# A change to a kernel

A Trainium2 kernel in Tile. Each change is traced through the code before it is run; then its result is given, and at the end why.

## The inputs

From the reference program:

~~~python
kernel_name = 'mk_gnn_preln_d1_gnn_r8_954763'
_drawn_inputs = setup_inputs
def setup_inputs(seed: int=0):
    np.random.seed(seed)
    _w = jnp.asarray
    def _rec_inputs():
        import jax
        import jax.numpy as jnp
        _gk = jax.random.key(seed)
        x = -0.000202 + 1 * jax.random.normal(jax.random.fold_in(_gk, 1), (12500, 128), jnp.float32)
        src = jax.random.randint(jax.random.fold_in(_gk, 2), (400000,), 0, 12500, jnp.int32)
        dst = jax.random.randint(jax.random.fold_in(_gk, 3), (400000,), 0, 12500, jnp.int32)
        _o = jnp.argsort(dst, stable=True)
        src = src[_o]
        dst = dst[_o]
        return (x, src, dst)
    x, src, dst = _rec_inputs()
    def _L0_gnn_setup():
        import jax, jax.numpy as jnp
        import numpy as np
        N_NODES = 6250
        N_EDGES = 100000
        DIM = 128
        BN_EPS = 1e-05
        key = jax.random.key(seed)
        ks = jax.random.split(key, 12)
        d = DIM
        s = 1.0 / np.sqrt(d)
        x = jax.random.normal(ks[0], (N_NODES, d), dtype=jnp.float32)
        edge_index = jax.random.randint(ks[1], (2, N_EDGES), 0, N_NODES, dtype=jnp.int64)
        W_msg = jax.random.uniform(ks[2], (d, d), jnp.float32, -s, s)
        b_msg = jax.random.uniform(ks[3], (d,), jnp.float32, -s, s)
        sa = 1.0 / np.sqrt(2 * d)
        W_att = jax.random.uniform(ks[4], (2 * d, 1), jnp.float32, -sa, sa)
        b_att = jax.random.uniform(ks[5], (1,), jnp.float32, -sa, sa)
        W_ih = jax.random.uniform(ks[6], (3 * d, d), jnp.float32, -s, s)
        b_ih = jax.random.uniform(ks[7], (3 * d,), jnp.float32, -s, s)
        W_hh = jax.random.uniform(ks[8], (3 * d, d), jnp.float32, -s, s)
        b_hh = jax.random.uniform(ks[9], (3 * d,), jnp.float32, -s, s)
        gamma = jnp.ones((d,), jnp.float32)
        beta = jnp.zeros((d,), jnp.float32)
        return {'x': x, 'edge_index': edge_index, 'W_msg': W_msg, 'b_msg': b_msg, 'W_att': W_att, 'b_att': b_att, 'W_ih': W_ih, 'b_ih': b_ih, 'W_hh': W_hh, 'b_hh': b_hh, 'gamma': gamma, 'beta': beta}
    _L0_gnn_all = _L0_gnn_setup()
    _L0_gnn_in = {k: v for k, v in _L0_gnn_all.items() if k in ('W_msg', 'b_msg', 'W_att', 'b_att', 'W_ih', 'b_ih', 'W_hh', 'b_hh', 'gamma', 'beta')}
    del _L0_gnn_all
    return {'x': x, 'src': src, 'dst': dst, 'L0_gnn_W_msg': _L0_gnn_in['W_msg'], 'L0_gnn_b_msg': _L0_gnn_in['b_msg'], 'L0_gnn_W_att': _L0_gnn_in['W_att'], 'L0_gnn_b_att': _L0_gnn_in['b_att'], 'L0_gnn_W_ih': _L0_gnn_in['W_ih'], 'L0_gnn_b_ih': _L0_gnn_in['b_ih'], 'L0_gnn_W_hh': _L0_gnn_in['W_hh'], 'L0_gnn_b_hh': _L0_gnn_in['b_hh'], 'L0_gnn_gamma': _L0_gnn_in['gamma'], 'L0_gnn_beta': _L0_gnn_in['beta']}
def setup_inputs(seed=0):
    import zlib
    import numpy as np
    out = dict(_drawn_inputs(seed))
    spreads = {'L0_gnn_gamma': (1.0, 0.2), 'L0_gnn_beta': (0.0, 0.1)}
    factors = {'L0_gnn_b_ih': 4.688, 'L0_gnn_b_hh': 4.889}
    for name, (base, spread) in spreads.items():
        noise = np.random.default_rng([zlib.crc32(name.encode()), seed]).standard_normal(out[name].shape)
        drawn = base * np.exp(spread * noise) if base else spread * noise
        out[name] = jnp.asarray(drawn.astype(out[name].dtype))
    for name, factor in factors.items():
        out[name] = (out[name] * factor).astype(out[name].dtype)
    return out
~~~

## The kernel

This version passes the check below.

~~~python
from contextlib import ExitStack
import concourse.bass as bass
import concourse.tile as tile
from concourse import mybir
from concourse._compat import with_exitstack
F32 = mybir.dt.float32
BF16 = mybir.dt.bfloat16
I32 = mybir.dt.int32
AF = mybir.ActivationFunctionType
OP = mybir.AluOpType
PSUM = bass.MemoryType.PSUM
DRAM = bass.MemoryType.DRAM
N = 12500
D = 128
E = 400000
P = 128
NB = -(-N // P)
NBF = N // P
REM = N - NBF * P
NCH = E // P
G = 512
NG = -(-N // G)
TW = 130
LN_EPS = 1e-5
BN_EPS = 1e-5
PER = N // NCH
XB = 44
D0 = XB * P
SL = 64
NT0 = -(-(P // PER * XB + 47) // P)
GW = G - 92
NS = XB // 4 + -(-(N - D0) // GW)
W = 92
C0 = (D0 - W // 2) // PER
T0 = C0 // P
NT = NCH // P
RT = NCH - NT * P
HH = NB // 2
NSTEP = 8
LAG = 2
K4 = 4
NC4 = -(-(NCH - C0) // K4) * K4
XAHEAD = 4
AHEAD = 8
HOT = [(-13 + 7 * i // 2) // 2 for i in range(NSTEP)]
CAHEAD = 1
EARLY = 80
def win0(c):
    return min(max(PER * c + 2 - W // 2, D0), N - W)
def rows(ap, offset, dims):
    return bass.AP(tensor=ap.tensor, offset=ap.offset + offset, ap=dims)
@with_exitstack
def gnn_kernel(ctx: ExitStack, tc: tile.TileContext, x, src, dst, w_msg, b_msg, w_att, b_att,
               w_ih, b_ih, w_hh, b_hh, gamma, beta, pairs, out):
    nc = tc.nc
    const = ctx.enter_context(tc.tile_pool(name="const", bufs=1))
    dram = ctx.enter_context(tc.tile_pool(name="dram", bufs=1, space=DRAM))
    table = dram.tile([N, TW], F32, name="table")
    hTd = dram.tile([P, N], F32, name="hTd")
    hnd = dram.tile([P, N], F32, name="hnd")
    lhd = dram.tile([P, XB * 2 * SL], BF16, name="lhd")
    aggd = dram.tile([N + P, D], F32, name="aggd")
    jp = const.tile([P, P], I32, name="jp")
    nc.gpsimd.iota(jp, pattern=[[1, P]], base=0, channel_multiplier=-1)
    ident = const.tile([P, P], F32, name="ident")
    nc.vector.tensor_scalar(ident, jp, 0.0, None, op0=OP.is_equal)
    iw = const.tile([P, W, 2], BF16, name="iw")
    nc.gpsimd.iota(iw, pattern=[[1, W], [0, 2]], base=0, channel_multiplier=0,
                   allow_small_or_imprecise_dtypes=True)
    ilo = const.tile([P, P, 2], BF16, name="ilo")
    nc.gpsimd.iota(ilo, pattern=[[1, P], [0, 2]], base=1, channel_multiplier=0,
                   allow_small_or_imprecise_dtypes=True)
    ihi = const.tile([P, NB, 2], BF16, name="ihi")
    nc.gpsimd.iota(ihi, pattern=[[P, NB], [0, 2]], base=0, channel_multiplier=0,
                   allow_small_or_imprecise_dtypes=True)
    wcat = const.tile([P, TW], F32, name="wcat")
    bcat = const.tile([P, TW], F32, name="bcat")
    nc.vector.memset(bcat, 0.0)
    onec = const.tile([P, 1], F32, name="onec")
    nc.vector.memset(onec, 1.0)
    epsc = const.tile([P, 1], F32, name="epsc")
    nc.vector.memset(epsc, LN_EPS)
    nc.scalar.dma_start(wcat[:, 0:D], w_msg)
    nc.scalar.dma_start(wcat[:, D:D + 1], w_att[0:D, :])
    nc.scalar.dma_start(wcat[:, D + 1:D + 2], w_att[D:2 * D, :])
    nc.scalar.dma_start(bcat[:, 0:D], rows(b_msg, 0, [[0, P], [1, D]]))
    nc.scalar.dma_start(bcat[:, D:D + 1], rows(b_att, 0, [[0, P], [1, 1]]))
    wa2 = const.tile([P, P], F32, name="wa2")
    nc.vector.tensor_copy(wa2, wcat[:, D + 1:D + 2].to_broadcast([P, P]))
    braw = const.tile([P, 6], F32, name="braw")
    gb = const.tile([P, 2], F32, name="gb")
    brz = const.tile([P, 2], F32, name="brz")
    wT = const.tile([P, 6, P], F32, name="wT")
    stats = const.tile([P, NS, 6], F32, name="stats")
    NCNT = XB // 4 + 1
    cnt = const.tile([P, NCNT], F32, name="cnt")
    okay = const.tile([1, 1], I32, name="okay")
    tab = const.tile([P, NB, TW], F32, name="tab")
    dloc = const.tile([P, NC4], BF16, name="dloc")
    sidx = const.tile([P, NCH - C0], I32, name="sidx")
    def group(g):
        return g * G, min(G, N - g * G)
    def span(g):
        if g < XB // 4:
            return group(g)
        n0 = D0 + (g - XB // 4) * GW
        return n0, min(GW, N - n0)
    def blocks(n):
        return [(j, min(P, n - j * P)) for j in range(-(-n // P))]
    with tc.tile_pool(name="edges", bufs=1) as ep, tc.tile_pool(name="ell", bufs=4) as lp4, \
            tc.tile_pool(name="eps", bufs=2, space=PSUM) as eps, \
            tc.tile_pool(name="ln", bufs=4) as lp, \
            tc.tile_pool(name="lps", bufs=3, space=PSUM) as lps:
        first = tc.high_priority()
        first.__enter__()
        smp = ep.tile([P, NT0], I32, name="smp")
        with nc.allow_non_contiguous_dma(reason="one in 128"):
            nc.sync.dma_start(smp, rows(dst, 0, [[P, P], [P * P, NT0]]))
        smf = ep.tile([P, NT0], F32, name="smf")
        nc.vector.tensor_copy(smf, smp)
        sbc = ep.tile([P, NT0 * P], F32, name="sbc")
        for t0 in range(0, NT0, 4):
            ps = eps.tile([P, 4 * P], F32, name="ps")
            n = min(4, NT0 - t0)
            for t in range(n):
                nc.tensor.matmul(ps[:, t * P:(t + 1) * P],
                                 smf[:, t0 + t:t0 + t + 1].to_broadcast([P, P]), ident,
                                 start=True, stop=True)
            nc.scalar.copy(sbc[:, t0 * P:(t0 + n) * P], ps[:, :n * P])
        pcol = ep.tile([P, XB], F32, name="pcol")
        nc.gpsimd.iota(pcol, pattern=[[P, XB]], base=0, channel_multiplier=1,
                       allow_small_or_imprecise_dtypes=True)
        ones = ep.tile([P, P], F32, name="ones")
        nc.vector.memset(ones, 1.0)
        rowf = ep.tile([P, XB], F32, name="rowf")
        rowi = ep.tile([P, XB], I32, name="rowi")
        offf = ep.tile([P, XB], F32, name="offf")
        offi = ep.tile([P, XB], I32, name="offi")
        base = ep.tile([P, XB], F32, name="base")
        nc.gpsimd.iota(base, pattern=[[P // PER, XB]], base=-16, channel_multiplier=0,
                       allow_small_or_imprecise_dtypes=True)
        nc.vector.tensor_scalar(base, base, -1.0, None, op0=OP.max)
        QS = XB // 4
        rts = {}
        def edge_rows(i):
            q = slice(i * QS, i * QS + QS)
            for b in range(q.start, q.stop):
                k0, k1 = max(32 * b - 15, 0), 32 * b + 47
                junk = lp4.tile([P, P], F32, name="junk")
                nc.vector.scalar_tensor_tensor(junk[:, :k1 - k0], sbc[:, k0:k1], pcol[:, b:b + 1],
                                               ones[:, :k1 - k0], op0=OP.is_lt, op1=OP.mult,
                                               accum_out=rowf[:, b:b + 1])
            nc.vector.tensor_add(rowf[:, q], rowf[:, q], base[:, q])
            nc.vector.tensor_scalar(rowf[:, q], rowf[:, q], 0.0, None, op0=OP.max)
            nc.vector.tensor_copy(rowi[:, q], rowf[:, q])
            for b in range(q.start, q.stop):
                rts[b] = lp4.tile([P, P], I32, name="rt", bufs=XB)
                nc.gpsimd.indirect_dma_start(
                    out=rts[b], out_offset=None, in_=dst.rearrange("(r c) -> r c", c=P),
                    in_offset=bass.IndirectOffsetOnAxis(ap=rowi[:, b:b + 1], axis=0))
        def offsets(i):
            q = slice(i * QS, i * QS + QS)
            for b in range(q.start, q.stop):
                junk = lp4.tile([P, P], F32, name="junk")
                nc.vector.scalar_tensor_tensor(junk, rts[b], pcol[:, b:b + 1], ones,
                                               op0=OP.is_lt, op1=OP.mult,
                                               accum_out=offf[:, b:b + 1])
            nc.vector.scalar_tensor_tensor(offf[:, q], rowf[:, q], float(P), offf[:, q],
                                           op0=OP.mult, op1=OP.add)
            nc.vector.tensor_scalar(offf[:, q], offf[:, q], float(E - SL), 2.0,
                                    op0=OP.min, op1=OP.mult)
            nc.vector.tensor_copy(offi[:, q], offf[:, q])
        for i in range(4):
            edge_rows(i)
        first.__exit__(None, None, None)
        stack = ep.tile([P, SL], F32, name="stack")
        nc.vector.tensor_add(stack, ident[:, 0:SL], ident[:, SL:P])
        diag = []
        for i in range(2):
            t = ep.tile([P, 4, 2, P], F32, name=f"diag{i}")
            nc.vector.memset(t, 0.0)
            diag.append(t)
        raws = {}
        def edge_slots(i):
            raws[i] = lp4.tile([P, 4, SL, 2], I32, name="raw", bufs=XB // 4)
            for j in range(4):
                nc.gpsimd.indirect_dma_start(
                    out=raws[i][:, j, :, :].rearrange("p s t -> p (s t)"), out_offset=None,
                    in_=pairs,
                    in_offset=bass.IndirectOffsetOnAxis(ap=offi[:, 4 * i + j:4 * i + j + 1], axis=0))
        def parts(i):
            raw, dg, b0 = raws[i], diag[i % 2], 4 * i
            hit = lp4.tile([P, 4, SL], F32, name="hit")
            nc.vector.scalar_tensor_tensor(
                hit, raw[:, :, :, 1], 0.0, pcol[:, b0:b0 + 4, None].to_broadcast([P, 4, SL]),
                op0=OP.add, op1=OP.is_equal, accum_out=cnt[:, i:i + 1])
            lo = lp4.tile([P, 4, SL], I32, name="lo")
            nc.vector.tensor_scalar(lo, raw[:, :, :, 0], P - 1, None, op0=OP.bitwise_and)
            for h in range(2):
                r = slice(h * SL, (h + 1) * SL)
                nc.vector.scalar_tensor_tensor(dg[r, :, 0, r], lo[r], 1.0, hit[r],
                                               op0=OP.add, op1=OP.mult)
                nc.vector.tensor_sub(dg[r, :, 1, r], raw[r, :, :, 0], lo[r])
            ps = eps.tile([P, 4 * P], F32, name="ps")
            for j in range(8):
                nc.tensor.matmul(ps[:, j * SL:(j + 1) * SL], dg[:, j // 2, j % 2, :], stack,
                                 start=True, stop=True)
            lh = lp4.tile([P, 4 * P], BF16, name="lhw")
            nc.scalar.copy(lh, ps)
            nc.scalar.dma_start(lhd[:, b0 * P:b0 * P + 4 * P], lh)
        nc.vector.memset(tab[:, NBF, :], 0.0)
        xts = {}
        def load_x(g):
            n0, n = group(g)
            full = n // P
            xts[g] = lp.tile([P, 4, D], F32, name="xt", bufs=XAHEAD + 2)
            nc.sync.dma_start(xts[g][:, 0:full, :],
                              x[n0:n0 + full * P, :].rearrange("(t p) d -> p t d", p=P))
            if n % P:
                nc.sync.dma_start(xts[g][:n % P, full, :], x[n0 + full * P:n0 + n, :])
        for g in range(XAHEAD):
            load_x(g)
        def moments(g):
            if g + XAHEAD < NG:
                load_x(g + XAHEAD)
            mv = lp.tile([P, 4, 2], F32, name="mv")
            for j, k in blocks(group(g)[1]):
                st = lp.tile([P, 6], F32, name="st")
                nc.vector.bn_stats(st[:k], xts[g][:k, j, :])
                nc.vector.bn_aggr(mv[:k, j, :], st[:k])
            yield
            n0, n = group(g)
            bl = blocks(n)
            nb, full = len(bl), n // P
            rstd = lp.tile([P, 4, 1], F32, name="rstd")
            nmr = lp.tile([P, 4, 1], F32, name="nmr")
            for j0, j1, k in ((0, full, P), (full, nb, n % P)):
                if j0 == j1:
                    continue
                r = rstd[:k, j0:j1, :]
                nc.scalar.activation(r, mv[:k, j0:j1, 1:2], AF.Sqrt, bias=epsc[:k])
                nc.vector.reciprocal(r, r)
                nc.vector.scalar_tensor_tensor(nmr[:k, j0:j1, :], mv[:k, j0:j1, 0:1], -1.0, r,
                                               op0=OP.mult, op1=OP.mult)
            yield
            ht = lp.tile([P, 4, D], F32, name="ht")
            pt = lps.tile([P, G], F32, name="pt")
            for j, k in bl:
                nc.scalar.activation(ht[:k, j, :], xts[g][:k, j, :], AF.Relu,
                                     bias=nmr[:k, j, :], scale=rstd[:k, j, :])
                nc.tensor.transpose(pt[:, j * P:j * P + k], ht[:k, j, :], ident[:k, :k])
            yield
            hT = lp.tile([P, G], F32, name="hT")
            nc.scalar.copy(hT[:, :n], pt[:, :n])
            nc.sync.dma_start(hTd[:, n0:n0 + n], hT[:, :n])
            b0 = n0 // P
            for j0 in range(0, nb, 2):
                pm = lps.tile([P, 2, TW], F32, name="pm")
                for j, k in bl[j0:j0 + 2]:
                    nc.tensor.matmul(pm[:k, j - j0, :], hT[:, j * P:j * P + k], wcat,
                                     start=True, stop=True)
                ks = [k for _, k in bl[j0:j0 + 2]]
                if len(set(ks)) == 1:
                    nc.vector.tensor_add(tab[:ks[0], b0 + j0:b0 + j0 + len(ks), :],
                                         pm[:ks[0], :len(ks), :],
                                         bcat[:ks[0], None, :].to_broadcast([ks[0], len(ks), TW]))
                else:
                    for j, k in bl[j0:j0 + 2]:
                        nc.vector.tensor_add(tab[:k, b0 + j, :], pm[:k, j - j0, :], bcat[:k, :])
            nc.sync.dma_start(table[n0:n0 + full * P, :].rearrange("(t p) d -> p t d", p=P),
                              tab[:, b0:b0 + full, :])
            if n % P:
                nc.sync.dma_start(table[n0 + full * P:n0 + n, :], tab[:n % P, b0 + full, :])
        live = []
        def table_rows(g):
            for t in live:
                next(t, None)
            if g < NG:
                live.append(moments(g))
                next(live[-1])
            if len(live) > 4 or g >= NG:
                live[:] = live[1:]
        due = {}
        for i in range(4):
            due.setdefault(4 + 4 * i, []).append((offsets, i))
        for i in range(XB // 4):
            due.setdefault(4 + 4 * min(-(-(4 * i + 4) // QS) - 1, 3), []).append((edge_slots, i))
            due.setdefault(17 + i, []).append((parts, i))
        for g in range(max(NG + 4, 17 + XB // 4)):
            table_rows(g)
            for f, i in due.get(g, ()):
                f(i)
        w0 = ep.tile([P, NCH - C0], F32, name="w0")
        nc.gpsimd.iota(w0, pattern=[[PER, NCH - C0]], base=PER * C0 + 2 - W // 2,
                       channel_multiplier=0, allow_small_or_imprecise_dtypes=True)
        nc.vector.tensor_scalar(w0, w0, float(D0), float(N - W), op0=OP.max, op1=OP.min)
        if NC4 > NCH - C0:
            nc.vector.memset(dloc[:, NCH - C0:NC4], -1.0)
        for name, e in (("s", src), ("d", dst)):
            nt = NT - T0
            raw = ep.tile([P, nt + 1, P], I32, name="raw_e")
            nc.sync.dma_start(raw[:, 0:nt, :], rows(e, T0 * P * P, [[P, P], [P * P, nt], [1, P]]))
            nc.sync.dma_start(raw[:RT, nt, :], rows(e, NT * P * P, [[P, RT], [1, P]]))
            f = ep.tile([P, nt + 1, P], F32, name="f_e")
            nc.vector.tensor_copy(f[:, 0:nt, :], raw[:, 0:nt, :])
            nc.vector.tensor_copy(f[:RT, nt, :], raw[:RT, nt, :])
            for t0 in range(0, nt + 1, 4):
                ps = eps.tile([P, 4 * P], F32, name="ps")
                n = 0
                for t in range(t0, min(t0 + 4, nt + 1)):
                    k = P if t < nt else RT
                    nc.tensor.transpose(ps[:, n:n + k], f[:k, t, :], ident[:k, :k])
                    n += k
                c = (T0 + t0) * P - C0
                o = max(0, -c)
                cs = slice(c + o, c + n)
                if name == "s":
                    nc.vector.tensor_copy(sidx[:, cs], ps[:, o:n])
                else:
                    nc.vector.tensor_sub(dloc[:, cs], ps[:, o:n], w0[:, cs])
        ge = ep.tile([P, NCH - C0], F32, name="ge")
        dl = dloc[:, 0:NCH - C0]
        nc.vector.tensor_scalar(ge, dl, 0.0, None, op0=OP.is_ge)
        nc.vector.scalar_tensor_tensor(w0, dl, float(W), ge, op0=OP.is_lt, op1=OP.mult,
                                       accum_out=cnt[:, NCNT - 1:NCNT])
        tot = ep.tile([P, 1], F32, name="tot")
        nc.vector.tensor_reduce(tot, cnt, axis=mybir.AxisListType.X, op=OP.add)
        pc = eps.tile([P, 4 * P], F32, name="ps")
        nc.tensor.matmul(pc[0:1, 0:1], tot, onec, start=True, stop=True)
        nc.vector.tensor_copy(okay, pc[0:1, 0:1])
        wraw = ep.tile([P, 6, D], F32, name="wraw")
        nc.scalar.dma_start(wraw[:, 0:3, :], w_ih.rearrange("(g p) d -> p g d", p=P))
        nc.scalar.dma_start(wraw[:, 3:6, :], w_hh.rearrange("(g p) d -> p g d", p=P))
        with nc.allow_non_contiguous_dma(reason="a few vectors"):
            nc.scalar.dma_start(braw[:, 0:3], b_ih.rearrange("(g p) -> p g", p=P))
            nc.scalar.dma_start(braw[:, 3:6], b_hh.rearrange("(g p) -> p g", p=P))
            nc.scalar.dma_start(gb[:, 0:1], rows(gamma, 0, [[1, P], [1, 1]]))
            nc.scalar.dma_start(gb[:, 1:2], rows(beta, 0, [[1, P], [1, 1]]))
        nc.vector.tensor_add(brz, braw[:, 0:2], braw[:, 3:5])
        for i in range(6):
            t = eps.tile([P, 4 * P], F32, name="ps")
            nc.tensor.transpose(t[:, :P], wraw[:, i, :], ident)
            nc.vector.tensor_copy(wT[:, i, :], t[:, :P])
    def gru_steps(pool, psum, tag, g, agg, keep=None):
        n0, n = span(g)
        h = pool.tile([P, G], F32, name="gh")[:, :n]
        nc.sync.dma_start(h, hTd[:, n0:n0 + n])
        def gate(wi, wh):
            ps = psum.tile([P, G], F32, name="gp", tag=tag)[:, :n]
            if wh is not None:
                nc.tensor.matmul(ps, wT[:, wh, :], h, start=True, stop=wi is None)
            if wi is not None:
                nc.tensor.matmul(ps, wT[:, wi, :], agg, start=wh is None, stop=True)
            return ps
        r = pool.tile([P, G], F32, name="r")[:, :n]
        z = pool.tile([P, G], F32, name="z")[:, :n]
        nc.scalar.activation(r, gate(0, 3), AF.Sigmoid, bias=brz[:, 0:1])
        yield
        nc.vector.scalar_tensor_tensor(r, gate(None, 5), braw[:, 5:6], r, op0=OP.add, op1=OP.mult)
        yield
        nc.vector.tensor_add(r, gate(2, None), r)
        nc.scalar.activation(r, r, AF.Tanh, bias=braw[:, 2:3])
        yield
        nc.scalar.activation(z, gate(1, 4), AF.Sigmoid, bias=brz[:, 1:2])
        yield
        nc.vector.tensor_sub(h, h, r)
        nc.vector.tensor_mul(h, h, z)
        hn = h if keep is None else keep[:, n0:n0 + n]
        nc.vector.tensor_add(hn, h, r)
        nc.vector.bn_stats(stats[:, g, :], hn)
        if keep is None:
            nc.sync.dma_start(hnd[:, n0:n0 + n], hn)
    def gru(*args):
        for _ in gru_steps(*args):
            pass
    def load_rows(t, g):
        n0, n = group(g)
        full = n // P
        nc.sync.dma_start(t[:, 0:full, :],
                          x[n0:n0 + full * P, :].rearrange("(t p) d -> p t d", p=P))
        if n % P:
            nc.sync.dma_start(t[:n % P, full, :], x[n0 + full * P:n0 + n, :])
    def affine(pool):
        mv = pool.tile([P, 2], F32, name="bmv", bufs=1)
        nc.vector.bn_aggr(mv, stats)
        a = pool.tile([P, 2], F32, name="ba", bufs=1)
        nc.vector.tensor_scalar(a[:, 0:1], mv[:, 1:2], BN_EPS, None, op0=OP.add)
        nc.scalar.activation(a[:, 0:1], a[:, 0:1], AF.Sqrt)
        nc.vector.reciprocal(a[:, 0:1], a[:, 0:1])
        nc.vector.tensor_mul(a[:, 0:1], a[:, 0:1], gb[:, 0:1])
        nc.vector.tensor_mul(a[:, 1:2], mv[:, 0:1], a[:, 0:1])
        nc.vector.tensor_sub(a[:, 1:2], gb[:, 1:2], a[:, 1:2])
        return a
    def finish(psum, g, a, y, xr):
        n0, n = group(g)
        full = n // P
        if g % 3 == 2:
            nc.vector.tensor_scalar(y, y, a[:, 0:1], a[:, 1:2], op0=OP.mult, op1=OP.add)
        else:
            nc.scalar.activation(y, y, AF.Identity, bias=a[:, 1:2], scale=a[:, 0:1])
        pt = psum.tile([P, 4, P], F32, name="py")
        for j, k in blocks(n):
            nc.tensor.transpose(pt[:k, j, :], y[:, j * P:j * P + k], ident)
        nc.vector.tensor_add(xr[:, 0:full, :], pt[:, 0:full, :], xr[:, 0:full, :])
        eng = nc.sync if g % 2 else nc.scalar
        eng.dma_start(out[n0:n0 + full * P, :].rearrange("(t p) d -> p t d", p=P), xr[:, 0:full, :])
        if n % P:
            k = n % P
            nc.vector.tensor_add(xr[:k, full, :], pt[:k, full, :], xr[:k, full, :])
            eng.dma_start(out[n0 + full * P:n0 + n, :], xr[:k, full, :])
    with tc.tile_pool(name="main", bufs=1) as mp, tc.tile_pool(name="gath", bufs=16) as gp, \
            tc.tile_pool(name="gps", bufs=1, space=PSUM) as gps, \
            tc.tile_pool(name="aps", bufs=1, space=PSUM) as aps:
        def counted(hp, op, cps, mps):
            bufs = [hp.tile([P, HH, P], F32, name=f"att{i}") for i in range(3)]
            a2 = acc = agg = lh = None
            hot = {}
            cnts = {}
            nxt = (0, 0)
            off = NSTEP + LAG
            for s in range(2 * XB * NSTEP + 2 * off):
                k, t = divmod(s, NSTEP)
                b, h = divmod(k, 2)
                if b < XB:
                    if (b % 4, h, t) == (0, 0, 0):
                        hb = mp.tile([P, G], F32, name="hb")
                        nc.sync.dma_start(hb, hTd[:, b * P:b * P + G])
                        a2 = mps.tile([P, G], F32, name="a2d")
                        nc.tensor.matmul(a2, wa2, hb, start=True, stop=True)
                    o = b % 4 * P
                    for i in range(HH * t // NSTEP, HH * (t + 1) // NSTEP):
                        j = h * HH + i
                        nc.scalar.activation(bufs[k % 3][:, i, :], a2[:, o:o + P], AF.Sigmoid,
                                             bias=tab[:, j, D:D + 1])
                while nxt[0] < XB and off - CAHEAD + nxt[0] * 2 * NSTEP + HOT[nxt[1]] <= s:
                    b, i = nxt
                    if (b % 4, i) == (0, 0):
                        lh = mp.tile([P, 4, 2, SL], BF16, name="lh", bufs=2)
                        nc.sync.dma_start(lh, lhd[:, b * P:b * P + 4 * P])
                    ol = op.tile([P, 4, P, 2], BF16, name="ol")
                    oh = op.tile([P, 4, NB, 2], BF16, name="oh")
                    for o, io, j, n in ((ol, ilo, 0, P), (oh, ihi, 1, NB)):
                        nc.vector.tensor_tensor(
                            o, io[:, None, :, :].to_broadcast([P, 4, n, 2]),
                            lh[:, b % 4, j, 8 * i:8 * i + 8].rearrange("p (a o f) -> p a o f", a=4, o=1)
                            .to_broadcast([P, 4, n, 2]), op=OP.is_equal)
                    hot[b, i] = ol, oh
                    nxt = (b, i + 1) if i < NSTEP - 1 else (b + 1, 0)
                k, t = divmod(s - off + CAHEAD, NSTEP)
                b, h = divmod(k, 2)
                if 0 <= b < XB:
                    ol, oh = hot[b, t]
                    for e in range(2):
                        r = slice(e * SL, e * SL + SL)
                        c = cps.tile([P, 8, HH], F32, name="c", tag="ring")
                        for j in range(8):
                            u, f = divmod(j, 2)
                            nc.tensor.matmul(c[:, j, :], ol[r, u, :, f],
                                             oh[r, u, h * HH:(h + 1) * HH, f], start=True, stop=True)
                        cnts[k, t, e] = c
                k, t = divmod(s - off, NSTEP)
                for e in range(2):
                    if (k, t, e) in cnts:
                        c = cnts.pop((k, t, e))
                        d0 = e * SL + t * 8
                        av = bufs[k % 3][:, :, d0:d0 + 8]
                        nc.vector.tensor_mul(av, c.rearrange("p f s -> p s f"), av)
                k, t = divmod(s - 2 * off, NSTEP)
                b, h = divmod(k, 2)
                if b >= 0:
                    if (h, t) == (0, 0):
                        acc = mps.tile([P, P], F32, name="dacc")
                    n = NSTEP - 1 if h == 0 else NSTEP
                    u = t - NSTEP + n
                    for i in range(max(HH * u // n, 0), max(HH * (u + 1) // n, 0)):
                        j = h * HH + i
                        nc.tensor.matmul(acc, tab[:, j, 0:D], bufs[k % 3][:, i, :],
                                         start=j == 0, stop=j == NB - 1)
                    if (h, t) == (1, NSTEP - 1):
                        o = b % 4 * P
                        if o == 0:
                            agg = mp.tile([P, G], F32, name="aggc")
                        nc.vector.tensor_copy(agg[:, o:o + P], acc)
                        if o + P == G:
                            todo.append(gru_steps(mp, cps, "ring", b // 4, agg))
                yield
        fin = {}
        todo = []
        gts = {}
        def gather(c):
            gts[c] = gp.tile([P, TW], F32, name="gt")
            nc.gpsimd.indirect_dma_start(
                out=gts[c], out_offset=None, in_=table,
                in_offset=bass.IndirectOffsetOnAxis(ap=sidx[:, c - C0:c - C0 + 1], axis=0))
        def gathered(cps):
            for c in range(C0, C0 + AHEAD):
                gather(c)
            home = {c: min((win0(c) - D0) // GW, NS - XB // 4 - 1) for c in range(C0, NCH)}
            acc = before = None
            a2, s = None, -G
            for c0 in range(C0, NCH, K4):
                cs = range(c0, min(c0 + K4, NCH))
                oh = gp.tile([P, K4 // 2, W, 2], BF16, name="oh4", bufs=2)
                nc.vector.tensor_tensor(
                    oh, iw[:, None, :, :].to_broadcast([P, K4 // 2, W, 2]),
                    dloc[:, c0 - C0:c0 - C0 + K4].rearrange("p (a o f) -> p a o f", a=K4 // 2, o=1)
                    .to_broadcast([P, K4 // 2, W, 2]), op=OP.is_equal)
                sg = gp.tile([P, K4, W], F32, name="sg", bufs=3)
                for c in cs:
                    if c + AHEAD < NCH:
                        gather(c + AHEAD)
                    v = win0(c)
                    if v + W > s + G:
                        s = v
                        n = min(G, N - s)
                        hw = mp.tile([P, G], F32, name="hw")
                        nc.sync.dma_start(hw[:, :n], hTd[:, s:s + n])
                        a2 = aps.tile([P, G], F32, name="a2g")
                        nc.tensor.matmul(a2[:, :n], wa2, hw[:, :n], start=True, stop=True)
                    nc.scalar.activation(sg[:, c - c0, :], a2[:, v - s:v - s + W], AF.Sigmoid,
                                         bias=gts[c][:, D:D + 1])
                    if c == cs[-1]:
                        m = len(cs)
                        if m == K4:
                            nc.vector.tensor_mul(
                                sg.rearrange("p (a f) w -> p a f w", f=2),
                                oh.rearrange("p a w f -> p a f w"),
                                sg.rearrange("p (a f) w -> p a f w", f=2))
                        else:
                            for i in range(m):
                                nc.vector.tensor_mul(sg[:, i, :], oh[:, i // 2, :, i % 2], sg[:, i, :])
                    yield
                for c in cs:
                    gt = gts.pop(c)
                    v = win0(c)
                    g = home[c]
                    o = v - D0 - g * GW
                    first, end = g != home.get(c - 1), g != home.get(c + 1)
                    if first:
                        acc = gps.tile([P, G], F32, name="acc")
                    nc.tensor.matmul(acc[:, o:o + W], gt[:, 0:D], sg[:, c - c0, :],
                                     start=first, stop=end, skip_group_check=True)
                    if end:
                        m = o + W
                        ag = mp.tile([P, G], F32, name="agg", bufs=2)
                        nc.vector.tensor_copy(ag[:, :m], acc[:, :m])
                        if before is not None:
                            k = before[1] - GW
                            nc.vector.tensor_add(ag[:, :k], ag[:, :k], before[0][:, GW:GW + k])
                        before = ag, m
                        g += XB // 4
                        n = span(g)[1]
                        if fin:
                            todo.append(gru_steps(mp, fin["ps"], "gp", g, ag[:, :n], fin["hn"]))
                        else:
                            todo.append(gru_steps(mp, cps, "ring", g, ag[:, :n]))
                            fin_from[0] = g + 1
        def work():
            if todo and next(todo[0], todo) is todo:
                todo.pop(0)
        fin_from = [XB // 4]
        with tc.tile_pool(name="half", bufs=1) as hp, tc.tile_pool(name="hot", bufs=9) as op, \
                tc.tile_pool(name="cps", bufs=4, space=PSUM) as cps, \
                tc.tile_pool(name="mps", bufs=1, space=PSUM) as mps:
            na = 2 * XB * NSTEP + 2 * (NSTEP + LAG)
            nb = NCH - C0 - EARLY
            cn, gs = counted(hp, op, cps, mps), gathered(cps)
            done = 0
            for i in range(nb):
                next(gs)
                work()
                while done < na * (i + 1) // nb:
                    next(cn)
                    done += 1
            while todo:
                work()
        with tc.tile_pool(name="fin", bufs=1) as fp, tc.tile_pool(name="fps", bufs=2, space=PSUM) as fps:
            fin["hn"] = fp.tile([P, N], F32, name="hn")
            fin["ps"] = fps
            xs = fp.tile([P, NB, D], F32, name="xs")
            for g in range(fin_from[0]):
                n0, n = span(g)
                nc.sync.dma_start(fin["hn"][:, n0:n0 + n], hnd[:, n0:n0 + n])
            for g in range(NG):
                load_rows(xs[:, 4 * g:min(4 * g + 4, NB), :], g)
            for _ in gs:
                work()
            while todo:
                work()
            a = affine(fp)
            for g in range(NG):
                n0, n = group(g)
                finish(fps, g, a, fin["hn"][:, n0:n0 + n], xs[:, 4 * g:min(4 * g + 4, NB), :])
    rv = nc.values_load(okay[0:1, 0:1], min_val=0, max_val=E)
    with tc.If(rv < E):
        with tc.tile_pool(name="sl", bufs=2) as sp, \
                tc.tile_pool(name="slp", bufs=1, space=PSUM) as sps:
            zero = sp.tile([P, D], F32, name="zero", bufs=1)
            nc.vector.memset(zero, 0.0)
            for r0 in range(0, N + P, P):
                k = min(P, N + P - r0)
                nc.sync.dma_start(aggd[r0:r0 + k, :], zero[:k])
            before = sp.tile([P, P], F32, name="before", bufs=1)
            nc.vector.tensor_scalar(before, jp, 0.0, None, op0=OP.is_lt)
            dump = sp.tile([P, 1], F32, name="dump", bufs=1)
            nc.gpsimd.iota(dump, pattern=[[0, 1]], base=N, channel_multiplier=1,
                           allow_small_or_imprecise_dtypes=True)
            with tc.For_i(0, E, P) as e0:
                si = sp.tile([P, 1], I32, name="si")
                di = sp.tile([P, 1], I32, name="di")
                with nc.allow_non_contiguous_dma(reason="one index per partition"):
                    nc.sync.dma_start(si, src[bass.ds(e0, P)].rearrange("(p o) -> p o", o=1))
                    nc.sync.dma_start(di, dst[bass.ds(e0, P)].rearrange("(p o) -> p o", o=1))
                gs = sp.tile([P, TW], F32, name="gs")
                gd = sp.tile([P, TW], F32, name="gd")
                ga = sp.tile([P, D], F32, name="ga")
                for t, tab, i in ((gs, table, si), (gd, table, di), (ga, aggd, di)):
                    nc.gpsimd.indirect_dma_start(
                        out=t, out_offset=None, in_=tab,
                        in_offset=bass.IndirectOffsetOnAxis(ap=i[:, 0:1], axis=0))
                att = sp.tile([P, 1], F32, name="att")
                nc.scalar.activation(att, gs[:, D:D + 1], AF.Sigmoid, bias=gd[:, D + 1:D + 2])
                nc.vector.tensor_scalar(gs[:, 0:D], gs[:, 0:D], att, None, op0=OP.mult)
                df = sp.tile([P, 1], F32, name="df")
                nc.vector.tensor_copy(df, di)
                db = sp.tile([P, P], F32, name="db")
                nc.vector.tensor_copy(db, df.to_broadcast([P, P]))
                pd = sps.tile([P, P], F32, name="pd")
                nc.tensor.transpose(pd, db, ident)
                eq = sp.tile([P, P], F32, name="eq")
                nc.vector.tensor_scalar(eq, pd, df, None, op0=OP.is_equal)
                pm = sps.tile([P, D], F32, name="pms")
                nc.tensor.matmul(pm, eq, gs[:, 0:D], start=True, stop=True)
                nc.vector.tensor_add(ga, pm, ga)
                nf = sp.tile([P, 1], F32, name="nf")
                nc.vector.scalar_tensor_tensor(db, eq, 1.0, before, op0=OP.mult, op1=OP.mult,
                                               accum_out=nf)
                dd = sp.tile([P, 1], F32, name="ddi")
                nc.vector.tensor_scalar(nf, nf, 1.0, None, op0=OP.min)
                nc.vector.tensor_sub(dd, dump, df)
                nc.vector.tensor_mul(dd, dd, nf)
                wi = sp.tile([P, 1], I32, name="wi")
                nc.vector.tensor_add(wi, dd, df)
                nc.gpsimd.indirect_dma_start(
                    out=aggd, out_offset=bass.IndirectOffsetOnAxis(ap=wi[:, 0:1], axis=0),
                    in_=ga, in_offset=None)
        with tc.tile_pool(name="sg", bufs=2) as sp, \
                tc.tile_pool(name="sgp", bufs=1, space=PSUM) as sps:
            for g in range(NS):
                n0, n = span(g)
                at = sp.tile([P, 4, D], F32, name="at")
                pt = sps.tile([P, G], F32, name="ptr")
                for j, k in blocks(n):
                    nc.sync.dma_start(at[:k, j, :], aggd[n0 + j * P:n0 + j * P + k, :])
                    nc.tensor.transpose(pt[:, j * P:j * P + k], at[:k, j, :], ident[:k, :k])
                agg = sp.tile([P, G], F32, name="agg2")
                nc.vector.tensor_copy(agg[:, :n], pt[:, :n])
                gru(sp, sps, "gp", g, agg[:, :n])
            a = affine(sp)
            for g in range(NG):
                n0, n = group(g)
                y = sp.tile([P, G], F32, name="y")
                nc.sync.dma_start(y[:, :n], hnd[:, n0:n0 + n])
                xr = sp.tile([P, 4, D], F32, name="xr")
                load_rows(xr, g)
                finish(sps, g, a, y[:, :n], xr)
_INS = ["x", "src", "dst", "L0_gnn_W_msg", "L0_gnn_b_msg", "L0_gnn_W_att", "L0_gnn_b_att", "L0_gnn_W_ih",
        "L0_gnn_b_ih", "L0_gnn_W_hh", "L0_gnn_b_hh", "L0_gnn_gamma", "L0_gnn_beta"]
def kernel(**inputs):
    import numpy as _np
    import concourse.bacc as _bacc
    import concourse.tile as _tile
    from concourse.bass_utils import run_bass_kernel_spmd as _run
    nc = _bacc.Bacc("TRN2", target_bir_lowering=False, num_devices=1)
    arrays, args = {}, []
    for name in _INS:
        a = _np.ascontiguousarray(inputs[name])
        arrays[f"in_{name}"] = a
        args.append(nc.dram_tensor(f"in_{name}", a.shape, mybir.dt.from_np(a.dtype), kind="ExternalInput").ap())
    pairs = _np.ascontiguousarray(_np.stack([inputs["src"], inputs["dst"]], axis=-1).reshape(-1, 1))
    arrays["in_pairs"] = pairs
    args.append(nc.dram_tensor("in_pairs", pairs.shape, mybir.dt.from_np(pairs.dtype), kind="ExternalInput").ap())
    args.append(nc.dram_tensor("out_0", (N, D), F32, kind="ExternalOutput").ap())
    with _tile.TileContext(nc) as tc:
        gnn_kernel(tc, *args)
    r = _run(nc, [arrays], core_ids=[0])
    return r.results[0]["out_0"]
~~~

## The check

Each version is built for the chip and then run in the instruction-level simulator with its race detector on. The run must end, and the outputs must be finite and agree with the reference within bounds. A version can fail by a data race, a semaphore race, a deadlock, NaN or inf, wrong values, a read of memory that it has not written, or a refusal by the build. The simulator fills memory that was never written with NaN and refuses most reads of bytes that still belong to an earlier tile. Tile gives a tile its slot at its first write; tiles of one tag take their slots in the order in which the code first writes them, while other ready work may be reordered; a deadlock over slots is found when the kernel is built. The race detector takes semaphore waits and drains, with what follows from them, as order. Queue order serves between TensorE's matmuls and transposes, except in the row-tile case below; on another engine it does not order a compute instruction's write after an earlier compute instruction's read, whatever the distance. It also counts as data races, when nothing orders them, two engines on one PSUM bank and 32-partition quadrant, reads included; two matmuls from different row tiles of one tiling mode into one bank and quadrant; and two Pool instructions in which different Q7 cores both read or both write the same 16 partitions, the cores being counted from each operand's start partition. A wait on an engine's compute instruction covers its earlier compute instructions. Most reads of SBUF or PSUM bytes last written under another tensor's name are refused, padding included.

## Change 1, to the kernel above

~~~diff
--- before.py
+++ after.py
@@ -107,6 +107,7 @@
         return n0, min(GW, N - n0)
     def blocks(n):
         return [(j, min(P, n - j * P)) for j in range(-(-n // P))]
+    gp = ctx.enter_context(tc.tile_pool(name="gath", bufs=16))
     with tc.tile_pool(name="edges", bufs=1) as ep, tc.tile_pool(name="ell", bufs=4) as lp4, \
             tc.tile_pool(name="eps", bufs=2, space=PSUM) as eps, \
             tc.tile_pool(name="ln", bufs=4) as lp, \
@@ -280,23 +281,14 @@
                 next(live[-1])
             if len(live) > 4 or g >= NG:
                 live[:] = live[1:]
-        due = {}
-        for i in range(4):
-            due.setdefault(4 + 4 * i, []).append((offsets, i))
-        for i in range(XB // 4):
-            due.setdefault(4 + 4 * min(-(-(4 * i + 4) // QS) - 1, 3), []).append((edge_slots, i))
-            due.setdefault(17 + i, []).append((parts, i))
-        for g in range(max(NG + 4, 17 + XB // 4)):
-            table_rows(g)
-            for f, i in due.get(g, ()):
-                f(i)
         w0 = ep.tile([P, NCH - C0], F32, name="w0")
         nc.gpsimd.iota(w0, pattern=[[PER, NCH - C0]], base=PER * C0 + 2 - W // 2,
                        channel_multiplier=0, allow_small_or_imprecise_dtypes=True)
         nc.vector.tensor_scalar(w0, w0, float(D0), float(N - W), op0=OP.max, op1=OP.min)
         if NC4 > NCH - C0:
             nc.vector.memset(dloc[:, NCH - C0:NC4], -1.0)
-        for name, e in (("s", src), ("d", dst)):
+        def columns(name):
+            e = src if name == "s" else dst
             nt = NT - T0
             raw = ep.tile([P, nt + 1, P], I32, name="raw_e")
             nc.sync.dma_start(raw[:, 0:nt, :], rows(e, T0 * P * P, [[P, P], [P * P, nt], [1, P]]))
@@ -318,6 +310,33 @@
                     nc.vector.tensor_copy(sidx[:, cs], ps[:, o:n])
                 else:
                     nc.vector.tensor_sub(dloc[:, cs], ps[:, o:n], w0[:, cs])
+        def gru_weights(_):
+            wraw = ep.tile([P, 6, D], F32, name="wraw")
+            nc.scalar.dma_start(wraw[:, 0:3, :], w_ih.rearrange("(g p) d -> p g d", p=P))
+            nc.scalar.dma_start(wraw[:, 3:6, :], w_hh.rearrange("(g p) d -> p g d", p=P))
+            with nc.allow_non_contiguous_dma(reason="a few vectors"):
+                nc.scalar.dma_start(braw[:, 0:3], b_ih.rearrange("(g p) -> p g", p=P))
+                nc.scalar.dma_start(braw[:, 3:6], b_hh.rearrange("(g p) -> p g", p=P))
+                nc.scalar.dma_start(gb[:, 0:1], rows(gamma, 0, [[1, P], [1, 1]]))
+                nc.scalar.dma_start(gb[:, 1:2], rows(beta, 0, [[1, P], [1, 1]]))
+            nc.vector.tensor_add(brz, braw[:, 0:2], braw[:, 3:5])
+            for i in range(6):
+                t = eps.tile([P, 4 * P], F32, name="ps")
+                nc.tensor.transpose(t[:, :P], wraw[:, i, :], ident)
+                nc.vector.tensor_copy(wT[:, i, :], t[:, :P])
+        due = {}
+        for i in range(4):
+            due.setdefault(4 + 4 * i, []).append((offsets, i))
+        for i in range(XB // 4):
+            due.setdefault(4 + 4 * min(-(-(4 * i + 4) // QS) - 1, 3), []).append((edge_slots, i))
+            due.setdefault(NG + 1 + i // 2, []).append((parts, i))
+        due[9] = [(columns, "s")] + due.get(9, [])
+        due[14] = [(columns, "d")] + due.get(14, [])
+        due[18] = [(gru_weights, 0)] + due.get(18, [])
+        for g in range(NG + 1 + XB // 8 + 1):
+            table_rows(g)
+            for f, i in due.get(g, ()):
+                f(i)
         ge = ep.tile([P, NCH - C0], F32, name="ge")
         dl = dloc[:, 0:NCH - C0]
         nc.vector.tensor_scalar(ge, dl, 0.0, None, op0=OP.is_ge)
@@ -328,19 +347,6 @@
         pc = eps.tile([P, 4 * P], F32, name="ps")
         nc.tensor.matmul(pc[0:1, 0:1], tot, onec, start=True, stop=True)
         nc.vector.tensor_copy(okay, pc[0:1, 0:1])
-        wraw = ep.tile([P, 6, D], F32, name="wraw")
-        nc.scalar.dma_start(wraw[:, 0:3, :], w_ih.rearrange("(g p) d -> p g d", p=P))
-        nc.scalar.dma_start(wraw[:, 3:6, :], w_hh.rearrange("(g p) d -> p g d", p=P))
-        with nc.allow_non_contiguous_dma(reason="a few vectors"):
-            nc.scalar.dma_start(braw[:, 0:3], b_ih.rearrange("(g p) -> p g", p=P))
-            nc.scalar.dma_start(braw[:, 3:6], b_hh.rearrange("(g p) -> p g", p=P))
-            nc.scalar.dma_start(gb[:, 0:1], rows(gamma, 0, [[1, P], [1, 1]]))
-            nc.scalar.dma_start(gb[:, 1:2], rows(beta, 0, [[1, P], [1, 1]]))
-        nc.vector.tensor_add(brz, braw[:, 0:2], braw[:, 3:5])
-        for i in range(6):
-            t = eps.tile([P, 4 * P], F32, name="ps")
-            nc.tensor.transpose(t[:, :P], wraw[:, i, :], ident)
-            nc.vector.tensor_copy(wT[:, i, :], t[:, :P])
     def gru_steps(pool, psum, tag, g, agg, keep=None):
         n0, n = span(g)
         h = pool.tile([P, G], F32, name="gh")[:, :n]
@@ -408,8 +414,7 @@
             k = n % P
             nc.vector.tensor_add(xr[:k, full, :], pt[:k, full, :], xr[:k, full, :])
             eng.dma_start(out[n0 + full * P:n0 + n, :], xr[:k, full, :])
-    with tc.tile_pool(name="main", bufs=1) as mp, tc.tile_pool(name="gath", bufs=16) as gp, \
-            tc.tile_pool(name="gps", bufs=1, space=PSUM) as gps, \
+    with tc.tile_pool(name="main", bufs=1) as mp, tc.tile_pool(name="gps", bufs=1, space=PSUM) as gps, \
             tc.tile_pool(name="aps", bufs=1, space=PSUM) as aps:
         def counted(hp, op, cps, mps):
             bufs = [hp.tile([P, HH, P], F32, name=f"att{i}") for i in range(3)]
~~~

### Trace

1. The diff, hunk by hunk.
 - Hunk 1: `gp = ctx.enter_context(tc.tile_pool(name="gath", bufs=16))` opens the SBUF gather pool before the `edges`, `ell` and `ln` pools. It stays open until the kernel ends.
 - Hunk 2: the `due` loop moves down, and the index loop becomes `columns(name)` (tags `raw_e`, `f_e`, `ps`; writes `sidx`, `dloc`; reads `w0`).
 - Hunk 3: `gru_weights(_)` takes over the weight loads (`wraw`, `braw`, `gb`, `brz`, `wT`). `due` is rebuilt, with `parts` at `NG + 1 + i // 2`, `columns` at 9 and 14, `gru_weights` at 18, and the loop over `range(NG + 1 + XB // 8 + 1)`.
 - Hunk 4: the old weight block goes.
 - Hunk 5: the main `with` no longer opens `gath`.

2. Constants. NB = 98, NCH = 3125, PER = 4, D0 = 5632, C0 = 5586 // 4 = 1396, NCH - C0 = 1729, NC4 = 1732, T0 = 10, NT = 24, RT = 53, NG = 25, NS = 11 + 17 = 28, NT0 = 12, QS = 11.

3. The new loop. The range is 25 + 1 + 5 + 1 = 32, so g runs 0 to 31. `parts` for i = 0, 1 lands at 26, i = 4, 5 at 28, i = 10 at 31. All eleven run. Does `table_rows` still drain? `moments(24)` is started at g = 24 and its remaining three sections run at 25, 26 and 27. Later trips slice a short or empty list, and `next(t, None)` tolerates an exhausted generator. This closes.

4. Order among the due calls. `offsets` runs at 4, 8, 12 and 16. `edge_slots` for i = 0, 1 runs at 4 (columns 0 to 7 of `offi`, within the first 11); i = 2 needs columns 8 to 11, and ceil(12/11) - 1 = 1 sends it to 8, after `offsets(1)`. At i = 10, min(3, 3) gives 16. Each list appends `offsets` first. `parts` at 26 or later follows every `edge_slots`. `raws` has 11 buffers for 11 tiles and `rt` 44 for 44, so delaying `parts` starves no slot.

5. `columns`. Could the moved function read something unwritten? `w0` is written by the iota and the clamp before the definition, and the tail of `dloc` by the memset. On "s", t0 = 0 gives c = 1280 - 1396 = -116, o = 116, so `sidx[:, 0:396]` is written. The last group, t0 = 12, holds tiles 12, 13 and 14: n = 128 + 128 + 53 = 309, c = 2816 - 1396 = 1420, end 1729. All columns are covered. `raw_e` and `f_e` have one slot each; the second call's first write waits for the release of the first call's tiles, whose readers are the copies and transposes issued earlier. No later instruction is needed for that release, so no cycle arises. Inside the function `f` is local and does not disturb the loop's `f`.

6. `ps` in `eps` has two slots, shared now by `columns`, `gru_weights` and `parts` interleaved with `moments`. Each use writes by TensorE, evacuates by VectorE or ScalarE, and then needs no further `ps` tile before release. `pt` and `pm` live in `lps`. No hold-and-wait across the two pools is visible. PSUM totals 2 + 3 × 2 = 8 banks, unchanged.

7. `gru_weights`. `wraw` is filled by two DMAs before the transposes; `brz` reads `braw` columns 0:2 and 3:5, both loaded first. `wT` is first read in `gru_steps`, afterwards. The later overwrite of `w0` by `scalar_tensor_tensor` follows `columns("d")` in code. `cnt[:, i]` gets all eleven `parts` columns, plus the last, before `tensor_reduce`. These close.

8. Space for hunk 1. Is there room for `gath` beside the edge phase? Bytes per partition, rounded to 32:
 - `const`: `jp`, `ident`, `ilo`, `wa2` 2048; `iw` 384 and `ihi` 416; `wcat` and `bcat` 1088; `wT` 3072; `stats` 672; `tab` 50976; `dloc` 3488; `sidx` 6944; small tiles about 256. About 69,340.
 - `edges`: `sbc` 6144; `diag` 8192; `w0` and `ge` 2 × 6944; `raw_e` and `f_e` 2 × 7680; `wraw` 3072; `ones` 512; `stack` 256; `pcol` and the five row tiles 6 × 192; `smp`, `smf`, `tot` 160. About 48,740.
 - `ell`: `junk` 2048; `rt` 44 × 512 = 22,528; `raw` 11 × 2048 = 22,528; `hit` 4096; `lo` 4096; `lhw` 4096. 59,392.
 - `ln`: `xt` 6 × 2048 = 12,288; `ht` 8192; `hT` 8192; small tiles 512. 29,184.
 Sum: about 206,660. The Trainium skill's SBUF page gives 224 KiB less a 16 KiB descriptor scratch, about 208 KiB or 212,992 bytes. The original leaves about 6,330.

9. The pool that moves. `gt` 16 × 544 = 8704; `oh4` 2 × 736 = 1472; `sg` 3 × 1472 = 4416. Together 14,592. Edge phase with `gath`: about 221,250, over 212,992 by about 8,260. Dropping the rounding gives about 220,600, still over by more than 7,000. Nothing in the diff shrinks an edge-phase tile: `wraw`, `raw_e` and `f_e` stay in `ep` with the same tags.

10. Is the 208 KiB figure borne out by the code? The main phase totals `const` 69,340 + `gath` 14,592 + `main` 18,432 + `half` 3 × 25,088 = 75,264 + `hot` 9 × (2048 + 1568) = 32,544, rounded about 210,170. That fits 212,992, and a tenth `hot` buffer would not. The passing version is thus consistent with the limit but does not prove it.

11. Could `gath` take no bytes until its first tile? Its tiles are first written after the edge pools close. If the builder reserved each tag only from its first use, the edge phase would stay at about 206,660 and fit. The printed lines do not say. A pool opened around others and still open while they are allocated is most plainly one whose space they cannot have.

12. Remaining places. `gathered` finds `gp` in the enclosing function, and nothing rebinds it. The slow path has `const`, `gath` and small pools, far below the limit. The final phase adds `hn` 50,016 and `xs` 50,176 to about 102,400, near 202,600, which fits.

13. Weighing. The new schedule of `parts`, `columns` and `gru_weights` closes on order, coverage and slots. The one fault is hunk 1: `gath` open across the edge phase asks for roughly 216 KiB of 208. The forecast is a refusal by the build for lack of SBUF space; the doubt left is whether the pool's bytes are reserved while it is open but unused.

Verdict before the run: the build refuses it (chance of passing: 25 in 100).

### Result

The version was refused by the build.

~~~text
ValueError: Not enough space for pool "ln" with 28.5 kb per partition, max_allocated=0 in MemoryType.SB. There was 20.28125 kb per partition left
  Pool allocated at kernel.py:113
  line 690, in kernel: gnn_kernel(tc, *args)
~~~

## Trying a fix

Steps 8 and 9 found this: with `gath` open, "ln" needs 28.5 kb and 20.28125 remain, 8,416 bytes short. A repair can shrink the edge phase. `wraw` (3072) and `ge` (6944) can reuse the finished `raw_e` and `f_e` slots, freeing 10,016 bytes while `gath` stays hoisted.

~~~diff
--- before.py
+++ after.py
@@ -291,8 +291,8 @@
             e = src if name == "s" else dst
             nt = NT - T0
-            raw = ep.tile([P, nt + 1, P], I32, name="raw_e")
+            raw = ep.tile([P, nt + 1, P], I32, name="raw_e", tag="raw_e")
             nc.sync.dma_start(raw[:, 0:nt, :], rows(e, T0 * P * P, [[P, P], [P * P, nt], [1, P]]))
             nc.sync.dma_start(raw[:RT, nt, :], rows(e, NT * P * P, [[P, RT], [1, P]]))
-            f = ep.tile([P, nt + 1, P], F32, name="f_e")
+            f = ep.tile([P, nt + 1, P], F32, name="f_e", tag="f_e")
             nc.vector.tensor_copy(f[:, 0:nt, :], raw[:, 0:nt, :])
             nc.vector.tensor_copy(f[:RT, nt, :], raw[:RT, nt, :])
@@ -312,5 +312,5 @@
                     nc.vector.tensor_sub(dloc[:, cs], ps[:, o:n], w0[:, cs])
         def gru_weights(_):
-            wraw = ep.tile([P, 6, D], F32, name="wraw")
+            wraw = ep.tile([P, 6, D], F32, name="wraw", tag="raw_e")
             nc.scalar.dma_start(wraw[:, 0:3, :], w_ih.rearrange("(g p) d -> p g d", p=P))
             nc.scalar.dma_start(wraw[:, 3:6, :], w_hh.rearrange("(g p) d -> p g d", p=P))
@@ -338,5 +338,5 @@
             for f, i in due.get(g, ()):
                 f(i)
-        ge = ep.tile([P, NCH - C0], F32, name="ge")
+        ge = ep.tile([P, NCH - C0], F32, name="ge", tag="f_e")
         dl = dloc[:, 0:NCH - C0]
         nc.vector.tensor_scalar(ge, dl, 0.0, None, op0=OP.is_ge)
~~~

Both slots hold 7680 bytes, above 3072 and 6916, so the edge phase fits with about 1,600 bytes spare. `wraw` and `ge` come after `columns("d")`, whose last readers need neither, so no slot cycle arises; both are written in full before being read. The main phase keeps its sizes. The risk is a fault in the new schedule that the refusal hid, which the trace's steps 3 to 7 make unlikely. Chance of passing: 87 in 100.

The patched version passed the check.

The run confirms that the two shared slots free enough space and that the new schedule of `parts`, `columns` and `gru_weights` closes; it was not run on a chip. The patch cures the fault and keeps `gath` hoisted. It gives up the separate slots of `wraw` and `ge`: the loads of `wraw` now wait for the copies out of the last `raw_e`, and the first write of `ge` for the transposes that read the last `f_e`. The shared slot of `wraw` was not tested alone.

## Why change 1 failed

A pool that is open keeps its bytes whether or not its tiles have been written. The message's remainder shows this: had `gath` taken nothing yet, 35,360 bytes would have been left, more than `ln` needs. The earlier kernel was protected because it opened `gath` only with `main`, after the edge pools had closed, so its edge phase of 206,656 bytes fitted.

On a chip. The build refuses this version, so no program exists and nothing reaches a chip.

The trace in hindsight. The forecast was right. Steps 8 and 9 decided it, with an overrun of "about 8,260" against the true 8,416; the gap lies in the assumed limit (160 bytes too high) and in rounding. For the same reason step 8's "The original leaves about 6,330" is too high: 6,176 bytes were left. Step 9's "Dropping the rounding gives about 220,600" is false: the unpadded sizes total about 220,180, though "over by more than 7,000" still holds. Step 11 left open whether an unused open pool holds bytes; the result settles that it does. Step 10's fit of the main phase recounts to 210,176, also below the implied limit of 212,832. The trace named no second fault, and the patched version showed none.

To carry over. When a pool's opening is moved ahead of other pools, add its whole tag-times-bufs size to every phase it now spans, even where its tiles are first written later, and compare with the about 208 KiB per partition that the SBUF page gives; by the message's remainder this build had 212,832 bytes, slightly less.
